# A change to a kernel

A Trainium2 kernel in raw Bass. Each change is traced through the code before it is run; then its result is given, and at the end why.

## The inputs

From the reference program:

~~~python
kernel_name = 'mk_seq_postln_d1_jaxref_r4_5884d6'
~~~

The reference program's inputs, by name, type and shape:

~~~text
L0_attn_x: float32 [4, 2048, 256]
L0_attn_W_in: float32 [256, 1024]
L0_attn_conv_w: float32 [512, 4]
L0_attn_conv_b: float32 [512]
L0_attn_W_x: float32 [512, 48]
L0_attn_W_dt: float32 [16, 512]
L0_attn_b_dt: float32 [512]
L0_attn_A_log: float32 [512, 16]
L0_attn_D: float32 [512]
L0_attn_W_out: float32 [512, 256]
L0_ffn_w_gate: int32 [768, 256]
L0_ffn_w_up: int32 [768, 256]
L0_ffn_w_down: int32 [256, 768]
~~~

## The kernel

This version passes the check below. Parts that the changes do not touch are left out, as marked.

~~~python
from contextlib import ExitStack
import numpy as np
import concourse.bass as bass
from concourse import mybir
F32 = mybir.dt.float32
F32R = mybir.dt.float32r
F16 = mybir.dt.float16
I32 = mybir.dt.int32
ALU = mybir.AluOpType
ACT = mybir.ActivationFunctionType
P = 128
T = 512
TT = T // P
KCONV = 4
HALO = KCONV - 1
LN_EPS = 1e-5
# ... lines 17 to 31 stand in the diff
K_FILLS = [name for name in FILLS if name not in F_FILLS]
# ... lines 33 to 52 stand in the diff
AHEAD = 2
SILUS = sorted(BEAT[name] for name in ("silu uz", "silu gate"))
SAVE_AT = 3
# ... lines 56 to 61 stand in the diff
                 w_down_t, out):
    rows, DM = x.shape
    DI = w_out.shape[0]
    NS = a_log.shape[1]
    R = w_dt.shape[0]
    HID = w_down_t.shape[0]
    SEQ = 2048
    NCH = rows // T
# ... lines 70 to 82 stand in the diff
    GROUPS = P // GROUP
    DBU = 4
    x_flat = x.rearrange("r d -> (r d)")
    out_flat = out.rearrange("r d -> (r d)")
    xt_v = x_t.rearrange("(k p) s -> p k s", p=P)
    b_rows = nc.dram_tensor("b_rows", [NS, T], F32, kind="Internal").ap()
    with ExitStack() as ctx:
        def sb(name, shape, dt=F32):
            return ctx.enter_context(nc.sbuf_tensor(name, shape, dt))
        def bank(name):
            return ctx.enter_context(nc.psum_tensor(name, [P, T], F32))
        def sem(name):
            return ctx.enter_context(nc.semaphore(name))
        win_s = sb("win_s", [P, KK, 2 * DI])
        wx_s = sb("wx_s", [P, DB, XD])
        ones_row = sb("ones_row", [XD, 1])
        wdt_s = sb("wdt_s", [R + 1, DI])
        wout_s = sb("wout_s", [P, DB, DM])
        wg_s = sb("wg_s", [P, KK, HID], F32R)
        wu_s = sb("wu_s", [P, KK, HID], F32R)
        wd_s = sb("wd_s", [P, HB, DM])
        convw_s = sb("convw_s", [P, DB, GROUPS])
        convb_s = sb("convb_s", [P, DB])
        a_s = sb("a_s", [P, DB, NS])
        d_s = sb("d_s", [P, DB])
        taps = sb("taps", [P, DB, GROUPS, GROUP])
        eye = sb("eye", [P, GROUP])
        ident = sb("ident", [P, P])
        eps_s = sb("eps_s", [P, 1])
        xt_s = sb("xt_s", [P, KK, T])
        xin = sb("xin", [P, DB, HALO + T + HALO])
        xs = sb("xs", [P, GROUPS, T])
        u = sb("u", [P, 2, DB, T])
        z = sb("z", [P, 2, DB, T])
        delta = sb("delta", [P, 2, DB, T])
        du = sb("du", [P, 2, DB, T])
        xd = sb("xd", [XD, T])
        ct = sb("ct", [P, 2, TT, NS])
        brep = sb("brep", [P, 2, PIECE, T])
        dbu = sb("dbu", [P, DBU, T])
# ... lines 123 to 129 stand in the diff
        row_sum, neg_mean, sq = sb("row_sum", [P, 2, TT]), sb("neg_mean", [P, TT]), sb("sq", [P, TT])
# ... lines 131 to 137 stand in the diff
        small_loaded = sem("small_loaded")
        ones_set = sem("ones_set")
# ... lines 140 to 146 stand in the diff
        xt_loaded, fp_ready, xin_ready = sem("xt_loaded"), sem("fp_ready"), sem("xin_ready")
        res_raw, conv_raw, u_ready, z_ready = sem("res_raw"), sem("conv_raw"), sem("u_ready"), sem("z_ready")
        xd_ready, ct_ready, softplus_step = sem("xd_ready"), sem("ct_ready"), sem("softplus_step")
        relu_ready = sem("relu_ready")
        delta_ready, du_ready, b_written = sem("delta_ready"), sem("du_ready"), sem("b_written")
        b_loaded = [sem(f"b_loaded{n}") for n in range(2)]
        xr_loaded = [sem(f"xr_loaded{n}") for n in range(2)]
        kp_ready, skip_done = sem("kp_ready"), sem("skip_done")
        y_ready, res1_done = sem("y_ready"), sem("res1_done")
        high_cut, high_ready, low_ready = sem("high_cut"), sem("high_ready"), sem("low_ready")
        gate_raw, gate_ready, hid_ready = sem("gate_raw"), sem("gate_ready"), sem("hid_ready")
        res2_done, mean_ready, sq_done = sem("res2_done"), sem("mean_ready"), sem("sq_done")
        rstd_step, nmr_ready, x1_ready = sem("rstd_step"), sem("nmr_ready"), sem("x1_ready")
# ... lines 160 to 166 stand in the diff
        def xt_place(c):
            return kb[:, 0:KK, :] if isinstance(c, int) and c == 1 else xt_s[:, :, :]
        def tap_rows(c, m, rows):
            if isinstance(c, int) and c == 0 and m:
                return (h[rows, 0, :, 0:T], h[rows, 1, :, 0:T], dbu[rows, :, :])[m - 1]
            return xs[rows, :, :]
        def after(eng, semaphore, value):
            if not isinstance(value, int) or value > 0:
                eng.wait_ge(semaphore, value)
        def fill_bank(name):
# ... lines 177 to 183 stand in the diff
                return FIRST_AT[name] + 1
            return c * NF + (F_AT[name] + 1)
        def ahead(beat):
            for start in SILUS:
# ... lines 188 to 190 left out
        def times_u(eng, unit, c, par, m):
# ... lines 192 to 196 left out
            unit.tensor_tensor(d, d, du[:, par, m, :], ALU.add).then_inc(delta_ready, 1)
            eng.wait_ge(delta_ready, c * DB + m + 1)
            unit.tensor_tensor(du[:, par, m, :], d, u[:, par, m, :], ALU.mult).then_inc(du_ready, 1)
        def steps(eng, step):
            step(0, 0, None)
            step(1, 1, None)
            with eng.Fori(0, (NCH - 4) // 2) as j:
# ... lines 204 to 208 left out
        def _(sp):
            def load_xt(c):
                sp.dma_start(xt_place(c), xt_v[:, :, bass.ds(c * T, T)]).then_inc(xt_loaded, 16)
            def tokens(flat, start):
                return flat[bass.ds(start, T * DM)].rearrange("(t p d) -> p t d", p=P, t=TT)
            def load_x(c, par):
                sp.dma_start(xr[:, par, :, :], tokens(x_flat, c * (T * DM))).then_inc(xr_loaded[par], 16)
            def store(c, par):
                sp.wait_ge(o_ready, TT * (c + 1))
                sp.dma_start(tokens(out_flat, c * (T * DM)), xr[:, par, :, :]).then_inc(out_stored, 16)
# ... lines 219 to 226 left out
            def write_b(c):
# ... lines 228 to 230 left out
                sp.dma_start(b_rows, xd[XB:XB + NS, :]).then_inc(b_written, 16)
# ... lines 232 to 243 left out
            sp.dma_start(win_s[:, :, 0:DI], w_in_v[:, :, 0:DI]).then_inc(win_loaded, 16)
            sp.dma_start(convw_s[:, :, :], conv_w.rearrange("p (m g) -> p m g", m=DB)).then_inc(conv_loaded, 16)
            sp.dma_start(convb_s[:, :], conv_b).then_inc(conv_loaded, 16)
            sp.dma_start(win_s[:, :, DI:2 * DI], w_in_v[:, :, DI:2 * DI]).then_inc(res_loaded, 16)
            w_x_v = w_x.rearrange("(m p) n -> p m n", p=P)
            sp.dma_start(wx_s[:, :, 0:R], w_x_v[:, :, 0:R]).then_inc(small_loaded, 16)
            sp.dma_start(wx_s[:, :, XB:XB + NS], w_x_v[:, :, R:R + NS]).then_inc(small_loaded, 16)
            sp.dma_start(wx_s[:, :, XC:XC + NS], w_x_v[:, :, R + NS:R + 2 * NS]).then_inc(small_loaded, 16)
            sp.dma_start(wdt_s[0:R, :], w_dt).then_inc(small_loaded, 16)
            sp.dma_start(wdt_s[R:R + 1, :], b_dt.rearrange("(a n) -> a n", a=1)).then_inc(small_loaded, 16)
            sp.dma_start(a_s[:, :, :], a_log.rearrange("(m p) n -> p m n", p=P)).then_inc(small_loaded, 16)
            sp.dma_start(d_s[:, :], d_skip).then_inc(small_loaded, 16)
# ... lines 256 to 274 left out
            def step(i, par, j):
                first, last = [isinstance(i, int) and i == c for c in (0, NCH - 1)]
                for kind, n in SP_ORDER:
# ... lines 278 to 285 left out
                    elif kind == "store" and not (isinstance(i, int) and i < 2):
                        store(i - 2, par)
                    elif kind == "load x" and not (isinstance(i, int) and i < 2):
                        sp.wait_ge(out_stored, 16 * (i - 1))
                        load_x(i, par)
                    elif kind == "xt" and not (isinstance(i, int) and i + 2 >= NCH):
                        after(sp, fp_ready, (i + 1) * NF + max(F_AT[name] for name in ("xin3", "res3")) + 1)
                        load_xt(i + 2)
            steps(sp, step)
            store(NCH - 2, NCH % 2)
            for t in range(TT):
                sp.wait_ge(o_ready, TT * (NCH - 1) + t + 1)
                sp.dma_start(out[(NCH - 1) * T + t * P:(NCH - 1) * T + (t + 1) * P, :], xr[:, (NCH - 1) % 2, t, :])\
                    .then_inc(out_stored, 16)
            sp.wait_ge(xt_loaded, 16 * NCH)
            sp.wait_ge(out_stored, 16 * (NCH - 1) + 16 * TT)
            sp.wait_ge(b_written, 16 * NCH)
        @block.tensor
        def _(pe):
            taken = {}
            for m in range(4):
                taken[f"xin{m}"] = (xin_ready, DB + 1, m + 2)
# ... lines 308 to 316 stand in the diff
                taken[f"x1t{k}"] = (low_ready, KK, k + 1)
            for m in range(HB):
                taken[f"gate{m}"] = (gate_raw, HB, m + 1)
                taken[f"up{m}"] = (hid_ready, HB, m + 1)
            def wait_bank(i, name):
                if isinstance(i, int) and i == -1:
                    if FIRST_AT[name] >= FIRST_BANKS:
                        s, _, count = taken[FIRST_FILLS[FIRST_AT[name] - FIRST_BANKS]]
# ... lines 325 to 327 left out
                while True:
                    n -= FILL_BANKS
                    if n < 0:
                        n = max(k for k in range(len(FILLS)) if (k - n) % FILL_BANKS == 0)
# ... lines 332 to 336 left out
                    if isinstance(i, int) and not 0 <= i + later < NCH or not front and seen:
# ... lines 338 to 343 left out
            def in_proj(c, name, m, k):
# ... lines 345 to 347 left out
                mm = nc.tensor.matmul(front_bank(c, name)[:, :], win_s[:, k, m * P:(m + 1) * P], xt_place(c)[:, k, :],
                                      start=(k == 0), stop=(k == KK - 1))
                if k == KK - 1:
                    mm.then_inc(fp_ready, 1)
            def conv(c, name, m):
# ... lines 353 to 359 left out
                for g in range(GROUPS):
                    mm = nc.tensor.matmul(front_bank(c, name)[g * GROUP:(g + 1) * GROUP, :], taps[:, m, g, :],
                                          tap_rows(c, m, slice(0, P))[:, g, :], start=True, stop=True)
                mm.then_inc(fp_ready, 1)
            def dt_b(c, par, m):
                if m == 0:
                    pe.wait_ge(u_ready, c + 1)
                    wait_bank(c - 1, "dtb")
                mm = nc.tensor.matmul(front_bank(c, "dtb")[0:XD, :], wx_s[:, m, :], u[:, par, m, :],
                                      start=(m == 0), stop=(m == DB - 1))
                if m == DB - 1:
                    mm.then_inc(fp_ready, 1)
            def turn_c(c):
                pe.wait_ge(xd_ready, 2 * c + 2)
                wait_bank(c - 1, "ct")
                for t in range(TT):
                    mm = nc.tensor.matmul(front_bank(c, "ct")[:, t * NS:(t + 1) * NS], xd[XC:XC + NS, t * P:(t + 1) * P],
                                          ident[XC:XC + NS, XC:XC + NS], start=True, stop=True)
                mm.then_inc(fp_ready, 1)
            def dt_proj(c, name, m):
                pe.wait_ge(xd_ready, 2 * c + 2)
# ... lines 381 to 392 stand in the diff
                    pe.wait_ge(y_ready, (c + 1) * DB)
                    wait_bank(c + 1, name)
                mm = nc.tensor.matmul(fill_bank(name)[:, 0:DM], kb[:, m, t * P:(t + 1) * P], wout_s[:, m, :],
                                      start=(m == 0), stop=(m == DB - 1))
                if m == DB - 1:
                    mm.then_inc(kp_ready, 1)
            def turn_x1(c, name, par, k):
                pe.wait_ge(x1_ready, (c + 1) * TT)
                wait_bank(c + 1, name)
                for t in range(TT):
                    mm = nc.tensor.transpose(fill_bank(name)[:, t * P:(t + 1) * P],
                                             xr[:, par, t, k * P:(k + 1) * P], ident[:, :])
                mm.then_inc(kp_ready, 1)
            def hidden(c, name, w, n, k):
                if k == 0:
                    pe.wait_ge(high_ready, (c + 1) * KK)
                    pe.wait_ge(low_ready, (c + 1) * KK)
                    wait_bank(c + 1, name)
                for half in range(2):
                    mm = nc.tensor.matmul(fill_bank(name)[:, :], w[:, k, n * P:(n + 1) * P], x1t[:, half, k, :],
                                          start=(k == 0 and half == 0), stop=(k == KK - 1 and half == 1))
                if k == KK - 1:
                    mm.then_inc(kp_ready, 1)
            def down(c, name, t, n):
                if n == 0:
                    pe.wait_ge(hid_ready, (c + 1) * HB)
                    wait_bank(c + 1, name)
                mm = nc.tensor.matmul(fill_bank(name)[:, 0:DM], kb[:, n, t * P:(t + 1) * P], wd_s[:, n, :],
                                      start=(n == 0), stop=(n == HB - 1))
                if n == HB - 1:
                    mm.then_inc(kp_ready, 1)
# ... lines 424 to 428 left out
            def fill(i, par, beat, front, back):
                for name, beats in FILL_AT.items():
# ... lines 431 to 433 left out
                    for part, at in enumerate(beats):
# ... lines 435 to 438 left out
                        elif kind == "res":
                            in_proj(i + 1, name, DB + n, part)
                        elif kind == "conv":
                            conv(i + 1, name, n)
                        elif kind == "dtb":
                            dt_b(i + 1, par, part)
                        elif kind == "ct":
                            turn_c(i + 1)
                        elif kind == "dt":
                            dt_proj(i + 1, name, n)
                        elif kind == "yt":
                            turn_sum(i - 1, name, par, n)
                        elif kind == "o":
                            out_proj(i - 1, name, n, part)
                        elif kind == "x1t":
                            turn_x1(i - 1, name, par, n)
                        elif kind == "gate":
                            hidden(i - 1, name, wg_s, n, part)
                        elif kind == "up":
# ... lines 458 to 482 stand in the diff
                for k in range(KK):
                    in_proj(0, f"xin{m}", m, k)
            pe.wait_ge(taps_ready, DB * GROUPS)
            pe.wait_ge(res_loaded, 16)
            for m in range(DB):
                conv(0, f"conv{m}", m)
                for k in range(KK):
# ... lines 490 to 497 left out
            for n, name in enumerate(FIRST_FILLS[-FIRST_BANKS:]):
                if n == FILL_BANKS:
                    for beat in range(NH):
                        fill_ahead(-1, beat)
                s, _, count = taken[name]
                pe.wait_ge(s, count)
            pe.wait_ge(w_loaded, 16 * 4)
            pe.wait_ge(w_ready, 3)
# ... lines 506 to 520 stand in the diff
            def copy(dst, src):
                return nc.scalar.activation(dst, src, ACT.Copy)
            def front(c, par, beat, j):
                if beat == 0:
                    start = T + HALO * ((j + 1) % 2) if j is not None and par == 0 else T
                    after(act, xin_ready, c * (DB + 1))
                    copy(xin[:, :, 0:HALO], xin[:, :, bass.ds(start, HALO)]).then_inc(xin_ready, 1)
                read_front(c, par, due(F_FILLS, beat))
            def read_front(c, par, names):
                for name in names:
# ... lines 531 to 533 left out
                    if name[:3] == "xin":
                        act.wait_ge(xin_ready, c * (DB + 1) + 1)
                        copy(xin[:, m, HALO:HALO + T], b[:, :]).then_inc(xin_ready, 1)
                    elif name[:3] == "res":
                        after(act, y_ready, (c - 2) * DB + m + 1)
                        copy(z[:, par, m, :], b[:, :]).then_inc(res_raw, 1)
                    elif name[:4] == "conv":
                        after(act, skip_done, (c - 2) * DB + m + 1)
# ... lines 542 to 547 left out
                    elif name == "ct":
                        copy(ct[:, par, :, :], b[:, 0:TT * NS].rearrange("p (t n) -> p t n", n=NS))\
                            .then_inc(ct_ready, 1)
                    else:
                        d = delta[:, par, m, :]
                        done = (c * DB + m) * 3
                        nc.scalar.activation(du[:, par, m, :], b[:, :], ACT.Relu).then_inc(relu_ready, 1)
                        nc.scalar.activation(d, b[:, :], ACT.Abs).then_inc(softplus_step, 1)
                        act.wait_ge(softplus_step, done + 1)
                        nc.scalar.activation(d, d, ACT.Exp, scale=-1.0).then_inc(softplus_step, 1)
                        act.wait_ge(softplus_step, done + 2)
                        nc.scalar.activation(d, d, ACT.Ln, bias=1.0).then_inc(softplus_step, 1)
            def silu_uz(c, par):
# ... lines 561 to 564 left out
                nc.scalar.activation(z[:, par, :, :], z[:, par, :, :], ACT.Silu).then_inc(z_ready, 1)
                nc.scalar.preload_act_table_set(EXP_SET)
            def silu_g(c):
                nc.scalar.preload_act_table_set(SILU_SET)
                act.wait_ge(gate_raw, (c + 1) * HB)
                nc.scalar.activation(kb[:, :, :], kb[:, :, :], ACT.Silu).then_inc(gate_ready, 1)
# ... lines 571 to 579 left out
            def reciprocal_std(c, par, which):
# ... lines 581 to 592 left out
                nc.scalar.activation(rstd[:, :], rstd[:, :], ACT.Exp, scale=-0.5).then_inc(rstd_step, 1)
            def normalise(c, par, which, done):
                act.wait_ge(nmr_ready, 2 * c + which + 1)
                for t in range(TT):
                    nc.scalar.activation(xr[:, par, t, :], xr[:, par, t, :], ACT.Identity, bias=nmr[:, t:t + 1],
                                         scale=rstd[:, t:t + 1]).then_inc(done, 1)
            def back(c, par, beat):
                alone = isinstance(c, int) and c == NCH - 1
                for name in due(K_FILLS, beat):
                    n = int(name[-1])
                    b = fill_bank(name)
                    if name[:3] == "x1t":
                        act.wait_ge(kp_ready, c * NK + K_AT[name] + 1)
                        copy(high16(n), b[:, :]).then_inc(high_cut, 1)
                        act.wait_ge(high_cut, c * KK + n + 1)
                        copy(x1t[:, 0, n, :], high16(n)).then_inc(high_ready, 1)
                    elif name[:4] == "gate":
                        act.wait_ge(kp_ready, c * NK + K_AT[name] + 1)
# ... lines 611 to 616 left out
            def tile_norm(c, par, which, t):
# ... lines 618 to 629 left out
                nc.scalar.activation(rstd[:, t:t + 1], rstd[:, t:t + 1], ACT.Exp, scale=-0.5).then_inc(rstd_step, 1)
                act.wait_ge(nmr_ready, 2 * c + k + 1)
                nc.scalar.activation(xr[:, par, t, :], xr[:, par, t, :], ACT.Identity, bias=nmr[:, t:t + 1],
                                     scale=rstd[:, t:t + 1]).then_inc((x1_ready, o_ready)[which], 1)
            def norms(c, par, beat):
                for which in tiles_due("mean", beat):
                    minus_mean(c, which)
                for which in tiles_due("rstd", beat):
                    reciprocal_std(c, par, which)
                for which in tiles_due("norm", beat):
                    normalise(c, par, which, (x1_ready, o_ready)[which])
            def exp(i, par, beat):
# ... lines 642 to 645 left out
                if slot is None:
                    dst, used = da[beat % 2], beat - 2
                    while ahead(used) is not None:
                        used -= 2
                else:
                    dst = da_ahead[:, slot, :]
                    window = SILUS.index(beat - slot - 1)
                    used = (SILUS[window - 1] - (0 if window else NH)) + 1 + slot
# ... lines 654 to 664 stand in the diff
            copy(xin[:, :, 0:HALO], xin[:, :, T:T + HALO]).then_inc(xin_ready, 1)
            read_front(0, 0, FIRST_FILLS[:FIRST_AT["conv3"] + 1])
            act.wait_ge(conv_raw, DB)
            nc.scalar.activation(u[:, 0, :, :], u[:, 0, :, :], ACT.Silu).then_inc(u_ready, 1)
            read_front(0, 0, ["res3"])
            act.wait_ge(res_raw, DB)
            nc.scalar.activation(z[:, 0, :, :], z[:, 0, :, :], ACT.Silu).then_inc(z_ready, 1)
            nc.scalar.preload_act_table_set(EXP_SET)
            act.wait_ge(small_loaded, 16 * 7)
            nc.scalar.activation(a_s[:, :, :], a_s[:, :, :], ACT.Exp).then_inc(a_exp, 1)
            read_front(0, 0, FIRST_FILLS[FIRST_AT["res3"] + 1:])
            act.wait_ge(a_ready, 1)
            def step(i, par, j):
                first, last = [isinstance(i, int) and i == c for c in (0, NCH - 1)]
# ... lines 679 to 686 stand in the diff
                        back(i - 1, 1 - par, beat)
                    if not last:
                        front(i + 1, 1 - par, beat, j)
                    if beat in SILUS:
                        for b in range(beat + 1, beat + 1 + AHEAD):
                            exp(i, par, b)
                    if beat == BEAT["silu uz"] and not last:
                        silu_uz(i + 1, 1 - par)
                    if beat == BEAT["silu gate"] and not first:
                        silu_g(i - 1)
            steps(act, step)
# ... lines 698 to 703 stand in the diff
                    nc.scalar.preload_act_table_set(EXP_SET)
        @block.gpsimd
        def _(pool):
            nc.gpsimd.memset(ident[:, :], 0.0).then_inc(ident_zero, 1)
            pool.wait_ge(ident_zero, 1)
            nc.gpsimd.affine_select(out=ident[:, :], in_=ident[:, :], compare_op=ALU.not_equal, fill=1.0, base=0,
                                    pattern=[[-1, P]], channel_multiplier=1).then_inc(ident_ready, 1)
            def gate_y(c, par, m):
                if m == 0:
                    pool.wait_ge(z_ready, c + 1)
                pool.wait_ge(skip_done, c * DB + m + 1)
                nc.gpsimd.tensor_tensor(kb[:, m, :], kb[:, m, :], z[:, par, m, :], ALU.mult).then_inc(y_ready, 1)
            def times_b(i, par, beat):
# ... lines 717 to 722 left out
                after(pool, h_ready, i * NH + beat + 1 - DBU)
                nc.gpsimd.tensor_tensor(dbu[:, beat % DBU, :], du[:, par, m, :],
                                        brep[:, n // PIECE % 2, n % PIECE, :], ALU.mult).then_inc(dbu_ready, 1)
            def shift(c, which):
                pool.wait_ge(mean_ready, 2 * c + which + 1)
                pool.wait_ge(rstd_step, 2 * (2 * c + which + 1))
                nc.gpsimd.tensor_tensor(nmr[:, :], neg_mean[:, :], rstd[:, :], ALU.mult).then_inc(nmr_ready, 1)
# ... lines 730 to 733 left out
            def step(i, par, j):
                first, last = [isinstance(i, int) and i == c for c in (0, NCH - 1)]
# ... lines 736 to 739 left out
                for beat in range(NH):
# ... lines 741 to 744 left out
                    elif beat == SAVE_AT and not first:
                        save_carry(i - 1, NS - 1, ended)
                    for which in [] if first else tiles_due("shift", beat):
                        shift(i - 1, which)
                    for which in [] if isinstance(i, int) and i < 2 else tiles_due("shift", NH + beat):
                        shift(i - 2, which)
                    for m in [] if first else tiles_due("gate y", beat):
                        gate_y(i - 1, 1 - par, m)
                    for m in [] if last else tiles_due("times u", beat):
                        times_u(pool, nc.gpsimd, i + 1, 1 - par, m)
            nc.gpsimd.memset(h[:, :, :, T:T + 1], 0.0).then_inc(zeros_set, 1)
            pool.wait_ge(zeros_set, 1)
            steps(pool, step)
            for beat in range(NH):
                for which in tiles_due("shift", NH + beat):
                    shift(NCH - 2, which)
        @block.vector
        def _(dve):
            def residual(c, par, name, which):
                n, t = K_AT[name], int(name[-1])
                dve.wait_ge(kp_ready, c * NK + n + 1)
                nc.vector.scalar_tensor_tensor(out=xr[:, par, t, :], in0=fill_bank(name)[:, 0:DM], scalar=1.0,
# ... lines 767 to 786 stand in the diff
                        else:
                            dve.wait_ge(gate_ready, c + 1)
                        dve.wait_ge(kp_ready, c * NK + n + 1)
                        nc.vector.scalar_tensor_tensor(out=kb[:, m, :], in0=fill_bank(name)[:, :], scalar=W_SCALE,
                                                       in1=kb[:, m, :], op0=ALU.mult, op1=ALU.mult)\
                            .then_inc(hid_ready, 1)
                    elif name[0] == "o":
# ... lines 794 to 796 left out
                        if alone:
                            tile_shift(c, 0, m)
                    elif name[:4] == "down":
                        residual(c, par, name, 1)
                        if alone:
                            tile_shift(c, 1, m)
                for k in tiles_due("x1 low", beat):
                    dve.wait_ge(high_cut, c * KK + k + 1)
                    nc.vector.tensor_tensor(x1t[:, 1, k, :], fill_bank(f"x1t{k}")[:, :], high16(k), ALU.subtract)\
                        .then_inc(low_ready, 1)
            def tile_shift(c, which, t):
# ... lines 808 to 810 left out
                nc.vector.tensor_scalar(neg_mean[:, t:t + 1], row_sum[:, which, t:t + 1], -1.0 / DM, None, ALU.mult)\
                    .then_inc(mean_ready, 1)
                dve.wait_ge(rstd_step, 2 * (2 * c + k + 1))
                nc.vector.scalar_tensor_tensor(out=nmr[:, t:t + 1], in0=neg_mean[:, t:t + 1], scalar=1.0,
                                               in1=rstd[:, t:t + 1], op0=ALU.mult, op1=ALU.mult)\
                    .then_inc(nmr_ready, 1)
            def scan(i, beat):
                n, m = beat // DB, beat % DB
# ... lines 819 to 841 stand in the diff
            nc.vector.memset(wx_s[:, :, XB + NS:XC], 0.0).then_inc(tiles_set, 1)
            nc.vector.memset(ones_row[:, :], 0.0).then_inc(ones_set, 1)
            dve.wait_ge(ones_set, 1)
            nc.vector.memset(ones_row[0:XB, :], 1.0).then_inc(ones_set, 1)
            dve.wait_ge(ones_set, 2)
            nc.vector.memset(ones_row[0:R, :], 0.0).then_inc(ones_set, 1)
# ... lines 848 to 854 left out
            nc.vector.tensor_reduce(eye[:, :], ident[:, :].rearrange("p (j k) -> p j k", k=KCONV), mybir.AxisListType.X,
                                    ALU.add).then_inc(eye_ready, 1)
            dve.wait_ge(eye_ready, 1)
            for m in range(DB):
                for g in range(GROUPS):
                    nc.vector.tensor_scalar(taps[:, m, g, :], eye[:, :], convw_s[:, m, g:g + 1], None, ALU.mult)\
# ... lines 861 to 864 left out
            nc.vector.tensor_scalar(wd_s[:, :, :], wd_s[:, :, :].bitcast(I32), W_SCALE, None, ALU.mult)\
                .then_inc(w_ready, 1)
            dve.wait_ge(a_exp, 1)
            nc.vector.tensor_scalar(a_s[:, :, :], a_s[:, :, :], -1.0, None, ALU.mult).then_inc(a_ready, 1)
            for m in range(DB):
                times_u(dve, nc.vector, 0, 0, m)
            def step(i, par, j):
# ... lines 872 to 887 stand in the diff
    xin = xin.reshape(w.shape[0], -1, KCONV, P // KCONV).swapaxes(2, 3).reshape(xin.shape)
    return np.concatenate([xin, res], axis=1)
def taps_first(w):
    group = P // KCONV
    return w.reshape(-1, group, KCONV).transpose(1, 2, 0).reshape(P, -1)
def kernel(L0_attn_x, L0_attn_W_in, L0_attn_conv_w, L0_attn_conv_b, L0_attn_W_x, L0_attn_W_dt, L0_attn_b_dt,
# ... lines 894 to 900 left out
    arrays = {
        "x": rows, "x_t": np.ascontiguousarray(rows.T),
        "w_in": groups_apart(np.asarray(L0_attn_W_in)), "conv_w": taps_first(np.asarray(L0_attn_conv_w)),
        "conv_b": np.asarray(L0_attn_conv_b).reshape(-1, P).T, "w_x": L0_attn_W_x,
        "w_dt": L0_attn_W_dt, "b_dt": L0_attn_b_dt, "a_log": L0_attn_A_log,
        "d_skip": np.asarray(L0_attn_D).reshape(-1, P).T, "w_out": L0_attn_W_out,
        "w_gate_t": np.asarray(L0_ffn_w_gate).T, "w_up_t": np.asarray(L0_ffn_w_up).T,
        "w_down_t": np.asarray(L0_ffn_w_down).T,
# ... lines 909 to 917 left out
~~~

## The check

Each version is built for the chip and then run in the instruction-level simulator with its race detector on. The run must end, and the outputs must be finite and agree with the reference within bounds. A version can fail by a data race, a semaphore race, a deadlock, NaN or inf, wrong values, a read of memory that it has not written, or a refusal by the build. The simulator fills memory that was never written with NaN and refuses most reads of bytes that still belong to an earlier tile.

## Change 1, to the kernel above

~~~diff
--- before.py
+++ after.py
@@ -17,15 +17,14 @@
 W_SCALE = 1.0 / 127.0
 EXP_SET = "natural_log_exp_and_others"
 SILU_SET = "silu_and_others"
-FILL_AT = {"xin0": (-1, -1), "xin1": (0, 0), "xin2": (2, 3), "yt0": (4,), "yt1": (5,), "yt2": (5,), "conv0": (7,),
-           "xin3": (8, 9), "yt3": (8,), "conv1": (11,), "o0": (13, 13, 14, 14), "o1": (14, 14, 14, 14),
-           "o2": (16, 16, 16, 16), "o3": (16, 16, 17, 17), "conv2": (17,), "res0": (19, 19), "conv3": (21,),
-           "res1": (24, 25), "res2": (25, 25), "x1t0": (29,), "x1t1": (30,), "res3": (31, 31), "gate0": (32, 32),
-           "gate1": (32, 32), "gate2": (33, 33), "gate3": (33, 33), "gate4": (34, 34), "gate5": (35, 35),
-           "up0": (38, 39), "dtb": (39, 39, 40, 40), "up1": (40, 40), "up2": (42, 43), "dt0": (43,), "dt1": (43,),
-           "ct": (44,), "up3": (45, 45), "up4": (45, 45), "up5": (46, 46), "dt2": (47,),
-           "down0": (49, 49, 49, 50, 50, 50), "down1": (51, 51, 51, 51, 52, 52), "dt3": (56,),
-           "down2": (56, 56, 57, 57, 57, 57), "down3": (59, 59, 60, 60, 60, 60)}
+FILL_AT = {"xin0": (-1, -1), "xin1": (0, 0), "xin2": (2, 2), "xin3": (3, 4), "yt0": (5,), "yt1": (6,), "conv0": (8,),
+           "conv1": (13,), "o0": (14, 14, 14, 15), "o1": (15, 15, 16, 16), "o2": (17, 17, 17, 17), "conv2": (18,),
+           "o3": (19, 19, 19, 20), "res0": (21, 21), "conv3": (23,), "res1": (24, 24), "res2": (26, 26),
+           "res3": (28, 28), "x1t0": (31,), "x1t1": (32,), "gate0": (35, 35), "gate1": (36, 36), "gate2": (37, 37),
+           "gate3": (38, 38), "gate4": (39, 39), "gate5": (40, 40), "dtb": (41, 41, 42, 42), "up0": (43, 43),
+           "ct": (44,), "dt0": (45,), "up1": (46, 46), "dt1": (47,), "up2": (48, 48), "up3": (49, 49), "dt2": (50,),
+           "up4": (51, 51), "up5": (52, 52), "dt3": (53,), "down0": (54, 54, 54, 55, 55, 55),
+           "down1": (56, 56, 56, 57, 57, 57), "down2": (58, 58, 58, 59, 59, 59), "down3": (60, 60, 60, 61, 61, 61)}
 FILLS = list(FILL_AT)
 FRONT = ("xin", "conv", "res", "dtb", "ct", "dt")
 F_FILLS = [name for name in FILLS if name.rstrip("0123456789") in FRONT]
@@ -33,20 +32,21 @@
 NF, NK = len(F_FILLS), len(K_FILLS)
 F_AT = {name: n for n, name in enumerate(F_FILLS)}
 K_AT = {name: n for n, name in enumerate(K_FILLS)}
-FILL_BANKS, HT_BANKS = 3, 3
-TURN_AT = (0, 0, 1, 2)
-READ_AT = {"xin0": 2, "xin1": 4, "xin2": 6, "yt0": 7, "yt1": 7, "yt2": 7, "conv0": 10, "xin3": 13, "yt3": 9,
-           "conv1": 16, "o0": 16, "o1": 17, "o2": 17, "o3": 18, "conv2": 22, "res0": 21, "conv3": 24, "res1": 27,
-           "res2": 27, "x1t0": 32, "x1t1": 32, "res3": 32, "gate0": 33, "gate1": 34, "gate2": 36, "gate3": 37,
-           "gate4": 37, "gate5": 38, "up0": 42, "dtb": 41, "up1": 42, "up2": 44, "dt0": 45, "dt1": 47, "ct": 48,
-           "up3": 46, "up4": 48, "up5": 48, "dt2": 50, "down0": 54, "down1": 55, "dt3": 61, "down2": 62,
-           "down3": 62}
-BEAT = {"gate y": [10, 13, 13, 13], "times u": [49, 52, 55, 63], "first sum": [7, 8, 9, 10], "x1 low": [31, 31],
-        "mean": [18, 62], "rstd": [20, 64], "shift": [22, 66], "norm": [24, 68], "silu uz": 33, "silu gate": 39}
+FILL_BANKS = 2
+UPPER = LOWER = 2
+TURN_AT, WEIGH_AT, ADD_AT, BACK_AT = (4, 6), (5, 7), (6, 8), (8, 10)
+GT = 4
+READ_AT = {"xin0": 1, "xin1": 2, "xin2": 3, "xin3": 5, "yt0": 7, "yt1": 8, "conv0": 10, "conv1": 15, "o0": 16,
+           "o1": 17, "o2": 19, "conv2": 20, "o3": 21, "res0": 22, "conv3": 24, "res1": 25, "res2": 27, "res3": 29,
+           "x1t0": 33, "x1t1": 34, "gate0": 36, "gate1": 37, "gate2": 38, "gate3": 39, "gate4": 40, "gate5": 41,
+           "dtb": 43, "up0": 45, "ct": 45, "dt0": 46, "up1": 47, "dt1": 48, "up2": 49, "up3": 50, "dt2": 51,
+           "up4": 52, "up5": 53, "dt3": 54, "down0": 56, "down1": 58, "down2": 60, "down3": 62}
+BEAT = {"gate y": [9, 10, 11, 12], "times u": [49, 52, 55, 58], "upper skip": [7, 7, 8, 8], "x1 low": [34, 35],
+        "mean": [22, 63], "rstd": [24, 65], "shift": [26, 67], "norm": [28, 69], "silu uz": 29, "silu gate": 41}
 FIRST_FILLS = ["xin0", "xin1", "xin2", "xin3", "conv0", "res0", "conv1", "res1", "conv2", "res2", "conv3", "res3",
                "dtb", "dt0", "dt1", "dt2", "dt3", "ct"]
 FIRST_AT = {name: n for n, name in enumerate(FIRST_FILLS)}
-FIRST_BANKS = FILL_BANKS + HT_BANKS
+FIRST_BANKS = FILL_BANKS + 4
 assert sorted(FIRST_FILLS) == sorted(F_FILLS)
 assert len(FIRST_FILLS) % FIRST_BANKS == 0
 STORE_AT = max(BEAT["norm"][1] + 1 - 64, 0)
@@ -56,6 +56,11 @@
 assert all(b - a > AHEAD + 1 for a, b in zip(SILUS, SILUS[1:]))
 def due(names, beat):
     return [name for name in names if READ_AT[name] == beat]
+def state_due(at, i, beat):
+    n, off = divmod(beat - at, 4)
+    if off:
+        return None
+    return (i, n) if n >= 0 else (i - 1, n + 16)
 def tiles_due(kind, beat):
     return [n for n, at in enumerate(BEAT[kind]) if at == beat]
 def mamba_swiglu(nc, x, x_t, w_in, conv_w, conv_b, w_x, w_dt, b_dt, a_log, d_skip, w_out, w_gate_t, w_up_t,
@@ -70,13 +75,14 @@
     PER_SEQ = SEQ // T
     KK, DB, HB = DM // P, DI // P, HID // P
     NH = NS * DB
-    NSUM = (NS - 1) * TT
-    NHT = NS * TT
+    NUP, NLOW = NS * UPPER, NS * LOWER
+    NSUM = (NS - 1) * LOWER
+    HALF = UPPER * P
     PIECE = 2
     NB = NS // PIECE
     assert conv_w.shape == (P, DI // (P // KCONV))
     assert PER_SEQ == 4
-    assert NH == NHT and DB == TT == 4 and KK == 2 and HB == 6 and NS == 16 and R == 16
+    assert DB == TT == UPPER + LOWER == 4 and KK == 2 and HB == 6 and NS == 16 and R == 16
     XB, XC = 32, 64
     XD = XC + NS
     GROUP = P // KCONV
@@ -123,7 +129,8 @@
         da_ahead = sb("da_ahead", [P, AHEAD, T])
         h = sb("h", [P, 2, DB, T + 1])
         carry = sb("carry", [P, NS, DB])
-        acc = sb("acc", [P, 2, TT, DI])
+        acc = sb("acc", [P, 2, LOWER, DI])
+        gt = sb("gt", [P, GT, DI])
         kb = sb("kb", [P, HB, T])
         xr = sb("xr", [P, 2, TT, DM])
         x1t = sb("x1t", [P, 2, KK, T], F32R)
@@ -131,7 +138,8 @@
         rstd = sb("rstd", [P, TT])
         nmr = sb("nmr", [P, TT])
         da = [bank(f"da{n}") for n in range(2)]
-        ht = [bank(f"ht{n}") for n in range(HT_BANKS)]
+        ht_upper, ht_lower = bank("ht_upper"), bank("ht_lower")
+        y_upper = [bank(f"y_upper{n}") for n in range(2)]
         fill_banks = [bank(f"fill{n}") for n in range(FILL_BANKS)]
         win_loaded, res_loaded = sem("win_loaded"), sem("res_loaded")
         conv_loaded, w_loaded = sem("conv_loaded"), sem("w_loaded")
@@ -140,7 +148,9 @@
         ident_zero, ident_ready, tiles_set = sem("ident_zero"), sem("ident_ready"), sem("tiles_set")
         taps_ready, a_exp, a_ready, w_ready = sem("taps_ready"), sem("a_exp"), sem("a_ready"), sem("w_ready")
         da_ready, dbu_ready, h_ready = sem("da_ready"), sem("dbu_ready"), sem("h_ready")
-        ht_ready, acc_begun, acc_done = sem("ht_ready"), sem("acc_begun"), sem("acc_done")
+        upper_turned, lower_turned = sem("upper_turned"), sem("lower_turned")
+        gt_ready, gt_back, upper_done = sem("gt_ready"), sem("gt_back"), sem("upper_done")
+        acc_begun, acc_done = sem("acc_begun"), sem("acc_done")
         carry_saved, zeros_set = sem("carry_saved"), sem("zeros_set")
         first_loaded = [sem(f"first_loaded{m}") for m in range(DB)]
         eye_ready, xs_loaded = sem("eye_ready"), sem("xs_loaded")
@@ -160,7 +170,8 @@
         o_ready, out_stored = sem("o_ready"), sem("out_stored")
         block = ctx.enter_context(nc.Block())
         def integers(n):
-            return acc[:, n, :, :].rearrange("p t d -> p (t d)")[:, 0:KK * HID].rearrange("p (k n) -> p k n", k=KK)
+            flat = (acc[:, :, :, :].rearrange("p n t d -> p (n t d)"), gt[:, :, :].rearrange("p n d -> p (n d)"))[n]
+            return flat[:, 0:KK * HID].rearrange("p (k n) -> p k n", k=KK)
         def high16(k):
             return kb[:, HB - KK + k, :].bitcast(F16)[:, 0:T]
         squares = kb[:, HB - 1, :].bitcast(mybir.dt.bfloat16).rearrange("p (t d) -> p t d", t=TT)
@@ -177,7 +188,7 @@
             return fill_banks[FILLS.index(name) % FILL_BANKS]
         def front_bank(c, name):
             if isinstance(c, int) and c == 0:
-                return (fill_banks + ht)[FIRST_AT[name] % FIRST_BANKS]
+                return (fill_banks + [ht_upper, ht_lower] + y_upper)[FIRST_AT[name] % FIRST_BANKS]
             return fill_bank(name)
         def front_filled(c, name):
             if isinstance(c, int) and c == 0:
@@ -308,9 +319,10 @@
                 taken[f"conv{m}"] = (conv_raw, DB, m + 1)
                 taken[f"res{m}"] = (res_raw, DB, m + 1)
                 taken[f"dt{m}"] = (softplus_step, 3 * DB, 3 * m + 1)
-                taken[f"yt{m}"] = (skip_done, DB, m + 1)
                 taken[f"o{m}"] = (res1_done, TT, m + 1)
                 taken[f"down{m}"] = (res2_done, TT, TT + m + 1)
+            for pair in range(2):
+                taken[f"yt{pair}"] = (skip_done, DB, 2 * pair + 2)
             taken["dtb"] = (xd_ready, 2, 2)
             taken["ct"] = (ct_ready, 1, 1)
             for k in range(KK):
@@ -381,12 +393,14 @@
                 wait_bank(c - 1, name)
                 nc.tensor.matmul(front_bank(c, name)[:, :], wdt_s[:, m * P:(m + 1) * P], xd[0:R + 1, :],
                                  start=True, stop=True).then_inc(fp_ready, 1)
-            def turn_sum(c, name, par, m):
+            def turn_sum(c, name, par, pair):
                 pe.wait_ge(acc_done, (c + 1) * NSUM)
                 wait_bank(c + 1, name)
-                for t in range(TT):
-                    mm = nc.tensor.transpose(fill_bank(name)[:, t * P:(t + 1) * P],
-                                             acc[:, par, t, m * P:(m + 1) * P], ident[:, :])
+                for k in range(2):
+                    for t in range(LOWER):
+                        m = 2 * pair + k
+                        mm = nc.tensor.transpose(fill_bank(name)[:, k * HALF + t * P:k * HALF + (t + 1) * P],
+                                                 acc[:, par, t, m * P:(m + 1) * P], ident[:, :])
                 mm.then_inc(kp_ready, 1)
             def out_proj(c, name, t, m):
                 if m == 0:
@@ -458,25 +472,45 @@
                             hidden(i - 1, name, wu_s, n, part)
                         else:
                             down(i - 1, name, n, part)
-            def turn(i, q):
-                n, t = q // TT, q % TT
+            def turn(bank, n, t):
+                for m in range(DB):
+                    mm = nc.tensor.transpose(bank[:, m * P:(m + 1) * P], h[:, n % 2, m, t * P:(t + 1) * P], ident[:, :])
+                return mm
+            def turn_upper(i, n, k):
                 pe.wait_ge(h_ready, i * NH + (n + 1) * DB)
-                before = ht_before(q)
-                if 0 <= before < TT:
-                    pe.wait_ge(acc_begun, i * TT + before + 1)
+                after(pe, gt_ready, i * NUP + n * UPPER + k)
+                turn(ht_upper, n, k).then_inc(upper_turned, 1)
+            def turn_lower(i, n, k):
+                pe.wait_ge(h_ready, i * NH + (n + 1) * DB)
+                before = n * LOWER + k - 1
+                if 0 <= before < LOWER:
+                    pe.wait_ge(acc_begun, i * LOWER + before + 1)
                 else:
-                    after(pe, acc_done, i * NSUM + (before if before < 0 else before - TT) + 1)
+                    after(pe, acc_done, i * NSUM + max(before - LOWER + 1, 0))
+                turn(ht_lower, n, UPPER + k).then_inc(lower_turned, 1)
+            def turn_back(i, n, k):
+                if n == 0 and k == 0:
+                    after(pe, upper_done, i * DB)
+                pe.wait_ge(gt_ready, i * NUP + n * UPPER + k + 1)
                 for m in range(DB):
-                    mm = nc.tensor.transpose(ht[q % HT_BANKS][:, m * P:(m + 1) * P],
-                                             h[:, n % 2, m, t * P:(t + 1) * P], ident[:, :])
-                mm.then_inc(ht_ready, 1)
-            def ht_before(q):
-                return q - HT_BANKS if q >= HT_BANKS else max(p for p in range(NHT) if (p - q) % HT_BANKS == 0) - NHT
-            def turns(i, beat):
-                n = beat // TT - 1
-                for t in range(TT):
-                    if TURN_AT[t] == beat % TT:
-                        turn(i - 1 if n < 0 else i, (NS - 1 if n < 0 else n) * TT + t)
+                    mm = nc.tensor.matmul(y_upper[m // 2][:, (m % 2) * HALF + k * P:(m % 2) * HALF + (k + 1) * P],
+                                          lhsT=gt[:, (n * UPPER + k) % GT, m * P:(m + 1) * P], rhs=ident[:, :],
+                                          is_transpose=True, start=(n == 0 and k == 0 and m % 2 == 0),
+                                          stop=(n == NS - 1 and k == UPPER - 1 and m % 2 == 1),
+                                          skip_group_check=True)
+                mm.then_inc(gt_back, 1)
+            def turns(i, beat, first, last):
+                for k in range(2):
+                    for at, kinds in ((TURN_AT[k], (turn_upper, turn_lower)), (BACK_AT[k], (turn_back,))):
+                        due_now = state_due(at, i, beat)
+                        if due_now is None or beat < at and first or beat >= at and last:
+                            continue
+                        c, n = due_now
+                        if kinds[0] is turn_back:
+                            turn_back(c, n, k)
+                        else:
+                            turn_upper(c, n, k)
+                            turn_lower(c, n, k)
             pe.wait_ge(win_loaded, 16)
             pe.wait_ge(ident_ready, 1)
             for m in range(DB):
@@ -506,15 +540,13 @@
             def step(i, par, j):
                 first, last = [isinstance(i, int) and i == c for c in (0, NCH - 1)]
                 for beat in range(NH):
-                    if not first or beat >= DB:
-                        turns(i, beat)
+                    turns(i, beat, first, False)
                     fill(i, 1 - par, beat, not last, not first)
                     if not (isinstance(i, int) and i + 2 >= NCH):
                         fill_ahead(i, beat)
             steps(pe, step)
             for beat in range(NH):
-                if beat < DB:
-                    turns(NCH, beat)
+                turns(NCH, beat, False, True)
                 fill(NCH, (NCH - 1) % 2, beat, False, True)
         @block.scalar
         def _(act):
@@ -654,11 +686,26 @@
                 after(act, h_ready, i * NH + used + 1)
                 nc.scalar.activation(dst[:, :], delta[:, par, m, :], ACT.Exp, scale=a_s[:, m, n:n + 1])\
                     .then_inc(da_ready, 1)
-            def begin_sum(i, par, q):
+            def weigh(i, par, n, k):
+                if n == 0:
+                    act.wait_ge(ct_ready, i + 1)
+                act.wait_ge(upper_turned, i * NUP + n * UPPER + k + 1)
+                after(act, gt_back, i * NUP + n * UPPER + k + 1 - GT)
+                nc.scalar.activation(gt[:, (n * UPPER + k) % GT, :], ht_upper[:, :], ACT.Copy, scale=ct[:, par, k, n:n + 1])\
+                    .then_inc(gt_ready, 1)
+            def begin_sum(i, par, k):
                 act.wait_ge(ct_ready, i + 1)
-                act.wait_ge(ht_ready, i * NHT + q + 1)
-                nc.scalar.activation(acc[:, par, q, :], ht[q % HT_BANKS][:, :], ACT.Copy, scale=ct[:, par, q, 0:1])\
+                act.wait_ge(lower_turned, i * NLOW + k + 1)
+                nc.scalar.activation(acc[:, par, k, :], ht_lower[:, :], ACT.Copy, scale=ct[:, par, UPPER + k, 0:1])\
                     .then_inc(acc_begun, 1)
+            def sums(i, par, beat, first, last):
+                for k in range(2):
+                    due_now = state_due(WEIGH_AT[k], i, beat)
+                    if due_now is not None and not (beat < WEIGH_AT[k] and first or beat >= WEIGH_AT[k] and last):
+                        c, n = due_now
+                        weigh(c, par if beat >= WEIGH_AT[k] else 1 - par, n, k)
+                    if beat == ADD_AT[k] and not last:
+                        begin_sum(i, par, k)
             nc.scalar.preload_act_table_set(SILU_SET)
             act.wait_ge(conv_loaded, 32)
             act.wait_ge(tiles_set, 5)
@@ -679,8 +726,7 @@
                 for beat in range(NH):
                     if ahead(beat) is None:
                         exp(i, par, beat)
-                    for t in tiles_due("first sum", beat):
-                        begin_sum(i, par, t)
+                    sums(i, par, beat, first, False)
                     if not (isinstance(i, int) and i < 2):
                         norms(i - 2, par, NH + beat)
                     if not first:
@@ -698,6 +744,7 @@
             for beat in range(NH):
                 if beat == READ_AT["gate0"]:
                     nc.scalar.preload_act_table_set(SILU_SET)
+                sums(NCH, NCH % 2, beat, False, True)
                 norms(NCH - 2, NCH % 2, NH + beat)
                 back(NCH - 1, (NCH - 1) % 2, beat)
                 if beat == READ_AT["gate5"]:
@@ -767,20 +814,27 @@
                                                in1=xr[:, par, t, :], op0=ALU.mult, op1=ALU.add,
                                                accum_out=row_sum[:, which, t:t + 1])\
                     .then_inc((res1_done, res2_done)[which], 1)
+            def skip(par, m, times, y, done):
+                nc.vector.scalar_tensor_tensor(out=kb[:, m, times], in0=u[:, par, m, times], scalar=d_s[:, m:m + 1],
+                                               in1=y[:, (m % 2) * HALF:(m % 2 + 1) * HALF], op0=ALU.mult, op1=ALU.add)\
+                    .then_inc(done, 1)
             def back(c, par, beat):
                 alone = isinstance(c, int) and c == NCH - 1
+                for m in tiles_due("upper skip", beat):
+                    dve.wait_ge(gt_back, (c + 1) * NUP)
+                    skip(par, m, slice(0, HALF), y_upper[m // 2], upper_done)
                 for name in due(K_FILLS, beat):
                     n, m = K_AT[name], int(name[-1])
                     if name[:2] == "yt":
-                        dve.wait_ge(kp_ready, c * NK + n + 1)
-                        nc.vector.scalar_tensor_tensor(out=kb[:, m, :], in0=u[:, par, m, :], scalar=d_s[:, m:m + 1],
-                                                       in1=fill_bank(name)[:, :], op0=ALU.mult, op1=ALU.add)\
-                            .then_inc(skip_done, 1)
-                        if alone:
-                            dve.wait_ge(z_ready, c + 1)
-                            dve.wait_ge(skip_done, c * DB + m + 1)
-                            nc.vector.tensor_tensor(kb[:, m, :], kb[:, m, :], z[:, par, m, :], ALU.mult)\
-                                .then_inc(y_ready, 1)
+                        for m in range(2 * m, 2 * m + 2):
+                            dve.wait_ge(kp_ready, c * NK + n + 1)
+                            skip(par, m, slice(HALF, T), fill_bank(name), skip_done)
+                            if alone:
+                                dve.wait_ge(z_ready, c + 1)
+                                dve.wait_ge(upper_done, c * DB + m + 1)
+                                dve.wait_ge(skip_done, c * DB + m + 1)
+                                nc.vector.tensor_tensor(kb[:, m, :], kb[:, m, :], z[:, par, m, :], ALU.mult)\
+                                    .then_inc(y_ready, 1)
                     elif name[:2] == "up":
                         if alone:
                             dve.wait_ge(gate_raw, c * HB + m + 1)
@@ -819,23 +873,28 @@
                 slot = ahead(beat)
                 dve.wait_ge(da_ready, i * NH + beat + 1)
                 dve.wait_ge(dbu_ready, i * NH + beat + 1)
-                after(dve, ht_ready, i * NHT + (n - 1) * TT)
+                after(dve, lower_turned, i * NLOW + (n - 1) * LOWER)
                 after(dve, carry_saved, i * NS + n - 1)
                 nc.vector.tensor_tensor_scan(h[:, n % 2, m, 0:T], da[beat % 2][:, :] if slot is None
                                              else da_ahead[:, slot, :], dbu[:, beat % DBU, :],
                                              carry[:, n, m:m + 1], ALU.mult, ALU.add).then_inc(h_ready, 1)
-            def sum_states(i, par, q):
-                n, t = q // TT, q % TT
+            def sum_states(i, par, n, k):
                 if n == 0:
                     return
-                dve.wait_ge(ht_ready, i * NHT + q + 1)
+                dve.wait_ge(lower_turned, i * NLOW + n * LOWER + k + 1)
                 if n == 1:
-                    dve.wait_ge(acc_begun, i * TT + t + 1)
+                    dve.wait_ge(acc_begun, i * LOWER + k + 1)
                 else:
-                    dve.wait_ge(acc_done, i * NSUM + q - 2 * TT + 1)
-                nc.vector.scalar_tensor_tensor(out=acc[:, par, t, :], in0=ht[q % HT_BANKS][:, :],
-                                               scalar=ct[:, par, t, n:n + 1], in1=acc[:, par, t, :],
+                    dve.wait_ge(acc_done, i * NSUM + (n - 2) * LOWER + k + 1)
+                nc.vector.scalar_tensor_tensor(out=acc[:, par, k, :], in0=ht_lower[:, :],
+                                               scalar=ct[:, par, UPPER + k, n:n + 1], in1=acc[:, par, k, :],
                                                op0=ALU.mult, op1=ALU.add).then_inc(acc_done, 1)
+            def sums(i, par, beat, first, last):
+                for k in range(2):
+                    due_now = state_due(ADD_AT[k], i, beat)
+                    if due_now is not None and not (beat < ADD_AT[k] and first or beat >= ADD_AT[k] and last):
+                        c, n = due_now
+                        sum_states(c, par if beat >= ADD_AT[k] else 1 - par, n, k)
             nc.vector.memset(carry[:, :, :], 0.0).then_inc(tiles_set, 1)
             nc.vector.memset(xin[:, :, T:T + 2 * HALO], 0.0).then_inc(tiles_set, 1)
             nc.vector.memset(wx_s[:, :, R:XB], 0.0).then_inc(tiles_set, 1)
@@ -872,16 +931,12 @@
                 first = isinstance(i, int) and i == 0
                 for beat in range(NH):
                     scan(i, beat)
-                    if beat > DB:
-                        sum_states(i, par, beat - DB - 1)
-                    elif not first:
-                        sum_states(i - 1, 1 - par, NHT - DB - 1 + beat)
+                    sums(i, par, beat, first, False)
                     if not first:
                         back(i - 1, 1 - par, beat)
             steps(dve, step)
-            for q in range(NHT - DB - 1, NHT):
-                sum_states(NCH - 1, (NCH - 1) % 2, q)
             for beat in range(NH):
+                sums(NCH, NCH % 2, beat, False, True)
                 back(NCH - 1, (NCH - 1) % 2, beat)
 def groups_apart(w):
     xin, res = w[:, :w.shape[1] // 2], w[:, w.shape[1] // 2:]
~~~

### Trace

1. Hunks in order.
- Tables: new FILL_AT, READ_AT and BEAT; FILL_BANKS 3 to 2; TURN_AT/WEIGH_AT/ADD_AT/BACK_AT pairs; GT=4; FIRST_BANKS stays 6.
- `state_due`; NUP=NLOW=32, NSUM=30, HALF=256.
- SBUF: `acc` loses two token tiles, `gt` appears. PSUM: `ht[3]` becomes `ht_upper`, `ht_lower`, `y_upper[2]`.
- Semaphores: `ht_ready` gives way to `upper_turned`, `lower_turned`, `gt_ready`, `gt_back`, `upper_done`.
- `integers`, `front_bank`, `taken["yt*"]`: remapped.
- PE: `turn_sum` by pairs; `turn_upper`, `turn_lower`, `turn_back`.
- ACT: `weigh`, `begin_sum`, `sums`. DVE: `skip`, upper skips, scan's wait, `sum_states`, `sums`; epilogues.

2. Space. DI=512: `acc` goes from 16 KiB to 8 KiB per partition and `gt` is 4*512*4 = 8 KiB, so the sum is unchanged. PSUM: 2+2+2+2 = 8 banks, as 2+3+3 was. `integers` takes 2*768 = 1536 of 2048 floats in each of `acc` and `gt`. PE runs `pe.wait_ge(w_ready, 3)` before its steps, and `weigh` waits on a later PE turn, so `gt` is not overwritten early. Closed.

3. `state_due`. For at=8: beat 8 gives (i,0); beat 60 gives n=13; beat 0 gives -2, so (i-1,14); beat 4 gives (i-1,15). For at=10: beats 2 and 6 give 14 and 15. For at=4: beat 0 gives (i-1,15). Thus 16 states per k, each once. The epilogue calls with i=NCH and `last` keep only beat<at, and parity `1 - par` is that of NCH-1. Closed.

4. Is `h` overwritten before both halves are turned? Scan of state n waits `lower_turned` >= i*32+(n-1)*2, which is all lower turns through n-2. Each lower turn follows its upper turn on PE, and the Trainium skill's TensorE page says matmuls start and complete in program order. n=0 waits 32i-2 (state 14, same half of `h`); n=1 waits 32i (state 15). Closed.

5. The single `ht` banks. `turn_upper` waits `gt_ready` = 32i+2n+k, every earlier weigh. `turn_lower`: n=0,k=1 has before=0, so acc_begun 2i+1; n=1,k=0 has before=1, so 2i+2; n=1,k=1 has before=2, so acc_done 30i+1; n=15,k=1 has before=30, so 30i+29, where the sum of (15,0) is number 29. n=0,k=0 waits 30i. Exact.

6. `gt` slots: (2n+k)%4, and 32%4=0, so slots continue over chunks. `weigh` waits `gt_back` >= index+1-4, the back turn of the slot's last user; `turn_back` waits `gt_ready` index+1. The first write precedes the first read. Closed.

7. `y_upper` accumulation. Bank 0 holds m=0,1 and bank 1 holds m=2,3. At n=0,k=0 only m=0 and m=2 have start, clearing the whole bank's bits. m=1 and m=3 then find clear bits and overwrite; so does k=1 in its own 128 columns. From n=1 on, bits are set and values add. The groups use disjoint columns, the idiom the PSUM page allows. Does a transpose add at all? That page denies it for 1- and 2-byte elements only; it says an fp32 transpose sets the bits, and for the fp32 case the Trainium skill does not say outright that it adds. Operands here are F32. `out = gt.T @ ident` gives [d, token], the orientation the skip needs. This remains the one unproved point, alongside the builder accepting `is_transpose` with `start=False`.

8. Reuse of `y_upper`. n=0,k=0 waits `upper_done` >= 4i, the prior chunk's four upper skips. The skips wait `gt_back` >= (c+1)*32, reached at PE beat 6 of the next step; skips run at DVE beats 7 and 8, and the next write is at PE beat 8. Before any of this, chunk 0's last six front fills put dt3 and ct in `y_upper`; PE waits `taken` for all six first. Closed.

9. `kb` halves. For `kb`, `gate_y` on Pool waits `skip_done` only, yet reads the upper half that `upper_done` signals. Is that a race? At beat 7 DVE issues upper skips 0 and 1, then lower 0 and 1; at beat 8 likewise 2 and 3. So `skip_done` m+1 comes from a later instruction on the same queue, and the PSUM page calls VectorE's queue strict FIFO. The kernel already relies on such a later completion: dt banks are released by Abs's `softplus_step` although Relu reads them before it. The last chunk's same-engine product waits both semaphores. WAR: PE's down matmuls read `kb` before beat 6's back turn, so `gt_back` covers them. `u` is released by `skip_done`, which follows the upper skip. Closed.

10. Layout. Lower turns use h tile UPPER+k, `ct` column UPPER+k and acc tile k; `turn_sum` lays m's half at k*256+t*128; `skip` reads `(m % 2) * HALF` and writes `slice(HALF, T)`. `turn_sum` waits 30(c+1) sums; the last is at DVE beat 4, PE fill at 5. Each skip has one PSUM input, legal for VectorE. Every `weigh` copies with a [P,1] scale, as `begin_sum` does.

11. `acc[par]` and `ct[par]` reuse. `begin_sum` waits a lower turn of chunk i, later on PE than `turn_sum` of i-2. `ct` for i+2 is written at beat 45 of step i+1; DVE's last read of chunk i is at beat 4, and ACT's conv0 read at beat 10 waits `skip_done` of chunk i. Closed.

12. Deadlock through two fill banks: there are 42 fills, even, so each waits for the fill two before. Tight pairs: o1 filled at 15 against conv1 read at 15; o3 at 19 against o2 at 19; dt0 at 45 against up0 at 45. At 15 ACT first weighs state 2,k=1, turned at PE 14. At 19 and 45 DVE needs turns from earlier beats, so none waits on a later PE beat. gate0 (35) follows x1 low (34); gate1 (36) follows 35; xin0 (63) follows down2 (60); xin1 (0) follows down3 (62).

13. Deadlock through the state chain. PE beat 8: upper (1,0) needs weigh (0,1), ACT 7; lower (1,0) needs begin_sum 1, ACT 8, whose lower turn was PE 6. DVE scan 8 needs lower_turned 2, PE 6; scan 12 needs PE 10, which needs DVE's sum at 10. At the seam, PE 4 lower (i,0,0) needs DVE's beat-4 sum; DVE scan 4 needs PE 2, which needs DVE 2. Back (i,0,0) at PE 8 needs DVE's beat-8 upper skips, needing PE 6. No cycle.

14. Norms: o3 read 21, mean 22, rstd 24, shift 26, norm 28, x1t0 at 31; down3 read 62, mean 63, norm 69. Silu windows 29 and 41 follow res3 (29) and gate5 (41). The epilogue's SILU set is active from 36 to 41, between the o and down norms. SP_ORDER and `wait_bank`'s middle are left out, so their inner ordering is not judged.

15. Weighing: no count or order fails in the printed lines. The riskiest new access is the accumulating fp32 transpose into `y_upper`: its bits close by `start=(n == 0 and k == 0 and m % 2 == 0)`, its reuse by `after(pe, upper_done, i * DB)`. What remains is whether fp32 transposes add, in which case the values match. The forecast is a pass.

Verdict before the run: it passes the check (chance of passing: 77 in 100).

### Result

The version passed the check.

## Why change 1 passed

A near version deadlocked:

~~~text
DeadlockException: Deadlock detected!
simulate(): machine quiescent with 28 timeline(s) still parked — deadlock:
  core 0 I-10745: parked on SemWait { wait: SyncWait { sync_type: semaphore, id: 149, ant_name: Some("kp_ready"), wait_mode: sem_ge_imm, wait_value: Some(1), wait_reg: None }, receive_overhead_ns: 7 }
  core 0 I-1264: parked on SemWait { wait: SyncWait { sync_type: semaphore, id: 135, ant_name: Some("conv_raw"), wait_mode: sem_ge_imm, wait_value: Some(9), wait_reg: None }, receive_overhead_ns: 29 }
[cut]
~~~

From that version to this one (the hunks that bear on the fault; one other is left out):

~~~diff
--- before.py
+++ after.py
@@ -18,13 +18,12 @@
 EXP_SET = "natural_log_exp_and_others"
 SILU_SET = "silu_and_others"
-FILL_AT = {"xin0": (-1, -1), "xin1": (0, 0), "xin2": (2, 3), "conv0": (7,),
-           "xin3": (8, 9), "yt0": (8,), "yt1": (9,), "conv1": (11,), "o0": (13, 13, 14, 14), "o1": (14, 14, 14, 14),
-           "o2": (16, 16, 16, 16), "o3": (16, 16, 17, 17), "conv2": (17,), "res0": (19, 19), "conv3": (21,),
-           "res1": (24, 25), "res2": (25, 25), "x1t0": (29,), "x1t1": (30,), "res3": (31, 31), "gate0": (32, 32),
-           "gate1": (32, 32), "gate2": (33, 33), "gate3": (33, 33), "gate4": (34, 34), "gate5": (35, 35),
-           "up0": (38, 39), "dtb": (39, 39, 40, 40), "up1": (40, 40), "up2": (42, 43), "dt0": (43,), "dt1": (43,),
-           "ct": (44,), "up3": (45, 45), "up4": (45, 45), "up5": (46, 46), "dt2": (47,),
-           "down0": (49, 49, 49, 50, 50, 50), "down1": (51, 51, 51, 51, 52, 52), "dt3": (56,),
-           "down2": (56, 56, 57, 57, 57, 57), "down3": (59, 59, 60, 60, 60, 60)}
+FILL_AT = {"xin0": (-1, -1), "xin1": (0, 0), "xin2": (2, 2), "xin3": (3, 4), "yt0": (5,), "yt1": (6,), "conv0": (8,),
+           "conv1": (13,), "o0": (14, 14, 14, 15), "o1": (15, 15, 16, 16), "o2": (17, 17, 17, 17), "conv2": (18,),
+           "o3": (19, 19, 19, 20), "res0": (21, 21), "conv3": (23,), "res1": (24, 24), "res2": (26, 26),
+           "res3": (28, 28), "x1t0": (31,), "x1t1": (32,), "gate0": (35, 35), "gate1": (36, 36), "gate2": (37, 37),
+           "gate3": (38, 38), "gate4": (39, 39), "gate5": (40, 40), "dtb": (41, 41, 42, 42), "up0": (43, 43),
+           "ct": (44,), "dt0": (45,), "up1": (46, 46), "dt1": (47,), "up2": (48, 48), "up3": (49, 49), "dt2": (50,),
+           "up4": (51, 51), "up5": (52, 52), "dt3": (53,), "down0": (54, 54, 54, 55, 55, 55),
+           "down1": (56, 56, 56, 57, 57, 57), "down2": (58, 58, 58, 59, 59, 59), "down3": (60, 60, 60, 61, 61, 61)}
 FILLS = list(FILL_AT)
 FRONT = ("xin", "conv", "res", "dtb", "ct", "dt")
~~~

The easiest place to break is the fill order with `FILL_BANKS = 2`, because fills share banks and the chunks two apart share `u`.

The near version puts `conv0` fourth and `yt0` sixth in `FILL_AT`, so `yt0` reuses `conv0`'s bank. In step 1 three waits then close a ring:
- PE's `yt0` of chunk 0 waits for `conv0` of chunk 2 to be read: `taken[f"conv{m}"] = (conv_raw, DB, m + 1)` gives 2*4+1 = 9, the message's `conv_raw` wait.
- ACT's read of that `conv0` first runs `after(act, skip_done, (c - 2) * DB + m + 1)`, which is `skip_done` 1.
- DVE raises `skip_done` only after `dve.wait_ge(kp_ready, c * NK + n + 1)`, which is 1, the message's other wait. PE's `yt0` would raise it.

The printed part of the message shows the first and third waits; the ACT wait follows from the code.

The passing order `"xin3": (3, 4), "yt0": (5,), "yt1": (6,), "conv0": (8,)` prevents this. `yt0` now reuses `xin2`'s bank and `yt1` reuses `xin3`'s. `conv0` and `conv1` take over the banks of `yt0` and `yt1`, so all four `skip_done` counts of a chunk can arrive without any conv read of the chunk two later. The rule comes from the code: a fill must not wait on a read that waits on that same fill.

The trace in hindsight. The forecast was right. Step 12 comes closest to the deciding point: its bank pairs recount correctly, and 42 fills do alternate over two banks. It checks beats, though, and leaves out the edge from the `conv0` read back to `skip_done`. Step 11 names that wait only as protection for `ct`, and step 13 does not follow it, so the near version's ring was not tested.



The result settles step 7's doubts for the builder and the simulator: the accumulating transposes into `y_upper` build and give values within the bounds. What the chip does with them is not run. Step 14 left the unseen part of `wait_bank` unjudged; step 12's two-back rule rests partly on it, and the message's value 9 agrees with that rule.

To carry over. When a change cuts the rotating PSUM banks or reorders their fills, follow each fill to the reader of its bank's previous user and through every semaphore that reader waits on, including those guarding its destination buffer, since a beat table alone does not show such a ring.
